# A change to a kernel

A Trainium2 kernel in raw Bass. Each change is traced through the code before it is run; then its result is given, and at the end why.

## The inputs

From the reference program:

~~~python
kernel_name = 'mk_metaformer_d2_conv_nchw512_r4_37a0b8'
~~~

The reference program's inputs, by name, type and shape:

~~~text
x: float32 [16, 128, 32, 32]
L0_conv_conv_w: float32 [128, 8, 3, 3]
L0_conv_bn1_gamma: float32 [128]
L0_conv_bn1_beta: float32 [128]
L0_conv_bn2_gamma: float32 [128]
L0_conv_bn2_beta: float32 [128]
L0_conv_prelu_a: float32 [128]
L0_ffn_W_router: float32 [128, 8]
L0_ffn_W1: float32 [8, 128, 512]
L0_ffn_b1: float32 [8, 512]
L0_ffn_W2: float32 [8, 512, 128]
L0_ffn_b2: float32 [8, 128]
L1_conv_w_v: float32 [16, 16, 8]
L1_conv_w1: float32 [8, 16, 8]
L1_conv_gn_gamma: float32 [64]
L1_conv_gn_beta: float32 [64]
L1_conv_w2: float32 [9, 8]
L1_conv_b2: float32 [9]
L1_ffn_gate_w: float32 [16, 128]
L1_ffn_gate_b: float32 [16]
L1_ffn_w1: float32 [16, 128, 64]
L1_ffn_w3: float32 [16, 128, 64]
L1_ffn_w2: float32 [16, 64, 128]
~~~

## The kernel

This version passes the check below. Parts that the changes do not touch are left out, as marked.

~~~python
from collections import namedtuple
from contextlib import ExitStack, contextmanager
import numpy as np
import concourse.bass as bass
from concourse import mybir
from concourse.alu_op_type import AluOpType as ALU
ACT = mybir.ActivationFunctionType
AX = mybir.AxisListType
F32, F16, BF16 = mybir.dt.float32, mybir.dt.float16, mybir.dt.bfloat16
I32, U32 = mybir.dt.int32, mybir.dt.uint32
IMAGES, C, SIDE = 16, 128, 32
PIX = SIDE * SIDE
TOKENS = IMAGES * PIX
HALF = 512
P = 128
TILES = TOKENS // P
FLIGHT = 4
TPI = PIX // P
PAD = SIDE + 2
GROUP_IN = 8
TAPS = 9
E0, H0 = 8, 512
KM = H0 // P
PAIRS = E0 * (E0 - 1) // 2
SLOT = P
# ... lines 26 to 32 stand in the diff
CMID, G8 = 8, 8
E1, M1, CAP = 16, 64, 256
TOP_G = 4
SCALE1 = 2.5
G1 = 8
BLOCK = 512
BT, BLOCKS = BLOCK // P, TOKENS // BLOCK
FIRST_BLOCKS = 4
FIRST_IMAGES = FIRST_BLOCKS * BLOCK // PIX
STEPS1 = 19
CLEARED1 = 4
UNIT1 = BLOCK // 2
WSCALE = 32.0
POOL_TAPS = 7
POOL_ADDS, OWN_ADDS = POOL_TAPS - 1, TAPS - POOL_TAPS - 1
WCOLS = 4 * H0 + C
EPS_C, EPS = 1e-6, 1e-5
REGION = TOKENS + SLOT
UNITS, UNIT_TILES = TOKENS // HALF, HALF // P
SPAN_UNITS = (2, 2, 2, 3, 3, 4, 4, 4, 4, 4)
SPANS, SPAN = len(SPAN_UNITS), max(SPAN_UNITS) * UNIT_TILES
SPAN_FIRST = [sum(SPAN_UNITS[:c]) for c in range(SPANS)]
SPAN_OF = [c for c in range(SPANS) for _ in range(SPAN_UNITS[c])]
ROW_UNITS, SENT_SETS = 12, 5
EARLY = 7
BASE_AT = {8 + 2 * e: e for e in range(E0)}
ROUND_AT = {n: e for e, n in enumerate((9, 11, 13, 15, 19, 23, 27, 29))}
BIAS_AT = 30
PERMS = ((0, 1, 2, 3, 4, 5, 6, 7), (3, 0, 1, 2, 5, 6, 7, 4), (2, 3, 0, 1, 6, 7, 4, 5), (1, 2, 3, 0, 7, 4, 5, 6),
         (4, 5, 6, 7, 0, 1, 2, 3), (5, 6, 7, 4, 3, 0, 1, 2), (6, 7, 4, 5, 2, 3, 0, 1), (7, 4, 5, 6, 1, 2, 3, 0))
PAIR_LIST = [(a, b) for a in range(E0) for b in range(a + 1, E0)]
@contextmanager
def by_two(engine, start, end):
    with engine.Fori(start // 2, end // 2) as i:
        yield i * 2
@contextmanager
def maybe_loop(engine, start, end):
    with engine.If(start < end):
        with engine.Fori(start, end) as i:
            yield i
def wait_apart(engine, sem, value, passed):
    engine.wait_ge(sem, value)
    engine.sem_inc(passed, 1)
def image(buf, n):
    return buf[:, bass.ds(n * PIX, PIX)]
# ... lines 78 to 98 left out
            dve.memset(env.ones32[:, :], 1.0).then_inc(cast, 1)
            dve.wait_ge(cast, 7)
def chain(engine, sem):
    count = [0]
    def link(instruction):
        count[0] += 1
        instruction.then_inc(sem, 1)
        engine.wait_ge(sem, count[0])
    return link
def phase_norm0(nc, env, a):
    X, Y = env.X, env.Y
    with ExitStack() as ctx:
        sem = lambda n: ctx.enter_context(nc.semaphore(n))
        loaded = [sem(f"n0_loaded{q}") for q in range(2)]
        cent_ready, sq_ready, var_ready = sem("n0_cent_ready"), sem("n0_sq_ready"), sem("n0_var_ready")
        ln_ready, rstd_ready, norm_free = sem("n0_ln_ready"), sem("n0_rstd_ready"), sem("n0_norm_free")
        zeroed, stats = sem("n0_zeroed"), sem("n0_stats")
        sq = [ctx.enter_context(nc.sbuf_tensor(f"n0_sq{k}", [P, HALF], F32)) for k in range(FLIGHT)]
        rs = [ctx.enter_context(nc.sbuf_tensor(f"n0_rs{k}", [P, HALF], F32)) for k in range(FLIGHT)]
        bank = lambda i: env.psum[i // 2][:, i % 2 * HALF:(i % 2 + 1) * HALF]
        cent, var = [bank(k) for k in range(FLIGHT)], [bank(FLIGHT + k) for k in range(FLIGHT)]
        units = TOKENS // HALF
        half = lambda buf, n: buf[:, bass.ds(n * HALF, HALF)]
        block = ctx.enter_context(nc.Block())
        def each(engine, body):
            with engine.Fori(0, units // FLIGHT - 1) as i:
                for k in range(FLIGHT):
                    body(i, k, False)
            for k in range(FLIGHT):
                body(units // FLIGHT - 1, k, True)
        @block.sync
        def _(sp):
            for q in range(2):
                sp.dma_start(image(X, q), a["x"][:, q, :]).then_inc(loaded[q], 16)
            with by_two(sp, 2, IMAGES) as n:
                for q in range(2):
                    sp.wait_ge(loaded[q], n * 8)
                    sp.dma_start(image(X, n + q), a["x"][:, bass.ds(n + q, 1), :]).then_inc(loaded[q], 16)
# ... lines 137 to 143 stand in the diff
            def center(i, k):
                pe.wait_ge(loaded[k // 2], i * 16 + 16)
                pe.wait_ge(norm_free, i * FLIGHT + k + 1)
                pe.matmul(cent[k], env.cen[:, :], half(X, i * FLIGHT + k), start=True, stop=True).then_inc(cent_ready, 1)
            def unit(i, k, last):
                pe.wait_ge(sq_ready, i * FLIGHT + k + 1)
                pe.matmul(var[k], env.avg[:, :], sq[k][:, :], start=True, stop=True).then_inc(var_ready, 1)
                if k == 0:
                    center(i, 3)
                elif not last:
                    center(i + 1, k - 1)
            for k in range(3):
                center(0, k)
            each(pe, unit)
        @block.scalar
        def _(act):
            def square(n, k):
                act.wait_ge(cent_ready, n + 1)
                act.activation(sq[k][:, :], cent[k], ACT.Square).then_inc(sq_ready, 1)
            def unit(i, k, last):
                n = i * FLIGHT + k
                if not last or k < 2:
                    square(n + 2, (k + 2) % FLIGHT)
                act.wait_ge(var_ready, n + 1)
                act.activation(rs[k][:, :], var[k], ACT.Ln, bias=env.eps[:, 0:1], scale=1.0).then_inc(ln_ready, 1)
                act.wait_ge(ln_ready, n + 1)
                act.activation(rs[k][:, :], rs[k][:, :], ACT.Exp, scale=-0.5).then_inc(rstd_ready, 1)
            act.preload_act_table_set("natural_log_exp_and_others")
            for k in range(2):
                square(k, k)
            each(act, unit)
        @block.vector
        def _(dve):
            dve.sem_inc(norm_free, FLIGHT)
            def unit(i, k, last):
                n = i * FLIGHT + k
                dve.wait_ge(rstd_ready, n + 1)
                dve.tensor_tensor(half(Y, n), cent[k], rs[k][:, :], ALU.mult).then_inc(norm_free, 1)
                dve.wait_ge(norm_free, n + FLIGHT + 1)
                dve.bn_stats(env.bnst[:, bass.ds(n * 6, 6)], half(Y, n)).then_inc(stats, 1)
            each(dve, unit)
            dve.wait_ge(stats, units)
def phase_conv(nc, env, a):
    Y, CONV, par = env.Y, env.CONV, env.par
    with ExitStack() as ctx:
        sem = lambda n: ctx.enter_context(nc.semaphore(n))
# ... lines 190 to 212 left out
        def _(dve):
# ... lines 214 to 240 left out
            with dve.Fori(0, IMAGES) as n_:
                dve.wait_ge(evac_free, n_ + 3)
                for h in range(2):
                    dve.bn_stats(env.bnst[:, bass.ds(n_ * 12 + h * 6, 6)],
                                 CONV[:, bass.ds(n_ * PIX + h * HALF, HALF)]).then_inc(stats, 1)
# ... lines 246 to 257 left out
        def _(act):
            link = chain(act, asteps)
            act.preload_act_table_set("natural_log_exp_and_others")
            act.sem_inc(evac_free, 2)
# ... lines 262 to 273 left out
            def evacuate(n, q):
                act.wait_ge(conv_ready, n + 1)
                act.activation(image(CONV, n), env.psum[2 + q][:, :], ACT.Copy).then_inc(evac_free, 1)
# ... lines 277 to 294 left out
        @block.tensor
        def _(pe):
            pe.wait_ge(w_spread, TAPS)
            for k in range(TAPS):
                mm = pe.matmul(env.psum[k // 8][:, (k % 8) * P:(k % 8 + 1) * P], spread[:, k, :], env.idb[:, :],
                               start=True, stop=True)
                if k in (7, TAPS - 1):
                    mm.then_inc(w_turned, 1)
            pe.wait_ge(w_ready, 2)
            with by_two(pe, 0, IMAGES) as n:
                for q in range(2):
                    pe.wait_ge(sign_ready, n + q + 1)
                    pe.wait_ge(evac_free, n + q + 1)
                    for h in range(2):
                        for k in range(TAPS):
                            dy, dx = divmod(k, 3)
                            mm = pe.matmul(env.psum[2 + q][:, h * HALF:(h + 1) * HALF], taps[:, k, :],
                                           padded[q][:, h * 16 + dy:h * 16 + dy + 16, dx:dx + SIDE],
                                           start=(k == 0), stop=(k == TAPS - 1))
                    mm.then_inc(conv_ready, 1)
Programs = namedtuple("Programs", "sync gpsimd tensor scalar vector")
def experts0(nc, env, ctx, tables, low_weights, early_rows, all_rows, pad):
    W, Y = env.weights, env.Y
    sem = lambda n: ctx.enter_context(nc.semaphore(n))
    taken = [0]
    def view(cols, dtype=F32):
        size = cols if dtype in (F32, U32) else cols // 2
        first, taken[0] = taken[0], taken[0] + size
        part = Y[:, first:first + size]
        return part if dtype is F32 else part.bitcast(dtype)
    landed = [sem(f"m0_landed{k}") for k in range(RING // 2)]
    rows_ready, turned, x_ready, xl_ready = sem("m0_rows_ready"), sem("m0_turned"), sem("m0_x_ready"), sem("m0_xl_ready")
    h_ready, hi_ready, h_split, y_ready = ([sem(f"m0_{n}{e}") for e in range(2)] for n in ("h_ready", "hi_ready", "h_split", "y_ready"))
    part_ready, out_ready, result_free = (sem(f"m0_{n}") for n in ("part_ready", "out_ready", "result_free"))
    stored, ready = [sem(f"m0_stored{k}") for k in range(LANDINGS)], sem("m0_ready")
    rows = view(RING * ROW).rearrange("p (k c) -> p k c", k=RING)
    halves = rows[:, :, :].rearrange("p k c -> p (k c)").bitcast(F16).rearrange("p (k c) -> p k c", k=RING)
    idh = view(P, F16)
# ... lines 333 to 339 stand in the diff
    part_cols = [slice(h * H0 // 2, (h + 1) * H0 // 2) for h in range(2)]
    at = lambda i: bass.ds(i % RING, 1)
    gate = lambda i, g: rows[:, at(i), C + g:C + g + 1].rearrange("p k c -> p (k c)")
    count = lambda engine, k, low, high: engine.value_load(env.totals[0:1, k:k + 1], min_val=low, max_val=high)
    def experts_sync(sp):
        def group(j, pads):
            def announce(k):
                sp.wait_ge(landed[k % (RING // 2)], j * 32 + (16 if k < RING // 2 else 32))
                sp.sem_inc(rows_ready, 1)
# ... lines 349 to 355 stand in the diff
                for p in pads[k]:
                    pad(sp, p)
            announce(RING - 1)
        sp.wait_ge(tables, 1)
        groups = count(sp, 1, ENTRIES // RING, ROW_TABLE // RING)
        early = count(sp, 3, PAIRS // RING, MAX_TILES // RING)
        early_rows(sp)
        group(0, [[]] * RING)
        group(1, [[p for p in range(PAIRS) if p * RING // PAIRS == k] for k in range(RING)])
        with sp.Fori(2, early) as j:
            group(j, [[]] * RING)
        all_rows(sp)
        with sp.Fori(early, groups) as j:
            group(j, [[]] * RING)
    def experts_gpsimd(pool):
        pool.wait_ge(tables, 1)
# ... lines 372 to 378 stand in the diff
                pool.sem_inc(result_free, 1)
            elif not isinstance(j, int):
                pool.wait_ge(stored[(k - 2) % LANDINGS], j * (16 * OUTS // LANDINGS))
                pool.sem_inc(result_free, 1)
        groups = count(pool, 2, ENTRIES // OUTS, MAX_TILES // OUTS + 1)
        for k in range(OUTS):
            send(0, k)
        with pool.Fori(1, groups) as j:
            for k in range(OUTS):
                send(j, k)
        pool.sem_inc(result_free, OUTS)
        for k in range(LANDINGS):
            pool.wait_ge(stored[k], groups * (16 * OUTS // LANDINGS))
    def experts_tensor(pe):
        def turn_rows(i):
            pe.wait_ge(rows_ready, i + 1)
            pe.wait_ge(x_ready, i + 1)
            pe.wait_ge(xl_ready, i + 1)
            for part_ in range(2):
                mm = pe.matmul(turn[part_],
                               halves[:, at(i), part_ * C:(part_ + 1) * C].rearrange("p k c -> p (k c)"), idh[:, :], start=True, stop=True)
            mm.then_inc(turned, 1)
        def up(i, e, expert):
            w = W[:, expert * WCOLS:(expert + 1) * WCOLS]
            pe.wait_ge(x_ready, i + 2)
            for m in range(KM):
                if m % 2 == 0:
                    pe.wait_ge(h_split[e], i * 2 + m // 2 + 1)
                out = hidden[e][m // 2][:, m % 2 * P:(m % 2 + 1) * P]
                high, low = w[:, m * P:(m + 1) * P], w[:, H0 + m * P:H0 + (m + 1) * P]
                pe.matmul(out, high, xh, start=True, stop=False)
                pe.matmul(out, low, xh, start=False, stop=False)
                if m == 0:
                    pe.wait_ge(xl_ready, i + 2)
                mm = pe.matmul(out, high, xl, start=False, stop=True)
                if m % 2 == 1:
                    mm.then_inc(h_ready[e], 1)
        def down(i, e, expert):
# ... lines 417 to 420 left out
            else:
                pe.wait_ge(out_ready, i + RING)
# ... lines 423 to 440 left out
        pe.sem_inc(part_ready, 1)
# ... lines 442 to 455 left out
    def experts_scalar(act):
        def take(i):
# ... lines 458 to 460 left out
            act.activation(xh[0:C - 1, :], turn[0][0:C - 1, :], ACT.Copy).then_inc(x_ready, 1)
# ... lines 462 to 469 left out
        act.sem_inc(x_ready, 1)
# ... lines 471 to 474 left out
        total = count(act, 0, ENTRIES, MAX_TILES)
        with act.Fori(0, total) as i:
            high(i + 1, 0)
            act.wait_ge(y_ready[0], i * 2 + 2)
            act.wait_ge(out_ready, i + RING)
            act.activation(part[:, :], y[0], ACT.Copy, scale=gate(i, 0)).then_inc(part_ready, 1)
            take(i + 2)
            high(i + 1, 1)
    def experts_vector(dve):
        dve.tensor_copy(idh[:, :], env.idf[:, :]).then_inc(ready, 1)
        dve.memset(x[96:P, 0, :], 1.0).then_inc(ready, 1)
        dve.memset(x[96:P, 1, :], 0.0).then_inc(ready, 1)
        for e in range(2):
            dve.sem_inc(h_split[e], 2)
        dve.sem_inc(out_ready, RING)
        dve.wait_ge(ready, 3)
        dve.sem_inc(xl_ready, 1)
        def take(i):
            dve.wait_ge(turned, i + 1)
            if not isinstance(i, int) or i > 0:
                dve.wait_ge(h_ready[1], i * 2)
            dve.tensor_copy(xl[0:C - 1, :], turn[1][0:C - 1, :]).then_inc(xl_ready, 1)
        def low(i, e, h):
            cols = part_cols[h]
            dve.wait_ge(hi_ready[e], i * 2 + h + 1)
            dve.scalar_tensor_tensor(hl[e][:, cols], hidden[e][h], 0.0, hh[e][:, cols], ALU.max, ALU.subtract).then_inc(h_split[e], 1)
        take(0)
        for e in range(2):
            for h in range(2):
                low(0, e, h)
        take(1)
        total = count(dve, 0, ENTRIES, MAX_TILES)
        with dve.Fori(0, total) as i:
            low(i + 1, 0, 0)
            take(i + 2)
            low(i + 1, 0, 1)
            low(i + 1, 1, 0)
            low(i + 1, 1, 1)
            dve.wait_ge(y_ready[1], i * 2 + 2)
# ... lines 514 to 526 stand in the diff
    with ExitStack() as ctx:
        sem = lambda n: ctx.enter_context(nc.semaphore(n))
        sb = lambda n, s, d=F32: ctx.enter_context(nc.sbuf_tensor(n, s, d))
        wr_loaded, wr_turned, mats_ready, coef = sem("t0_wr_loaded"), sem("t0_wr_turned"), sem("t0_mats_ready"), sem("t0_coef")
        sum_ready, relu_ready, mixed, x_ready = sem("t0_sum_ready"), sem("t0_relu_ready"), sem("t0_mixed"), sem("t0_x_ready")
        rows_ready, sq_ready, ln_ready, rstd_ready, scaled = (sem(f"t0_{x}") for x in
            ("rows_ready", "sq_ready", "ln_ready", "rstd_ready", "scaled"))
        normed, taken, steps = sem("t0_normed"), sem("t0_taken"), sem("t0_steps")
        hot_ready, prefix_ready, gap_ready, exp_ready = (sem(f"r0_{x}") for x in ("hot_ready", "prefix_ready", "gap_ready", "exp_ready"))
        routed, summed, counted, ends_ready = sem("r0_routed"), sem("r0_summed"), sem("r0_counted"), sem("r0_ends_ready")
        sent, padded = [sem(f"d0_sent{k}") for k in range(SENT_SETS)], [sem(f"d0_padded{k}") for k in range(2)]
        tables = sem("r0_tables")
        w_loaded, based, high, low = sem("w0_loaded"), sem("w0_based"), sem("w0_high"), sem("w0_low")
        wr, both = sb("t0_wr", [P, E0]), sb("t0_both", [P, C + E0])
        mix_u, mix_r = sb("t0_mix_u", [P, P]), sb("t0_mix_r", [P, P])
        edge = sb("t0_edge", [P, 2])
        u = [sb(f"t0_u{k}", [P, HALF]) for k in range(2)]
        r = [sb(f"t0_r{k}", [P, HALF]) for k in range(2)]
        rows = sb("d0_rows", [P, ROW_UNITS * UNIT_TILES, ROW])
        sq, var, rstd = sb("t0_sq", [P, UNIT_TILES, C]), sb("t0_var", [P, UNIT_TILES]), sb("t0_rstd", [P, UNIT_TILES])
        l, hit, l2 = (sb(f"r0_{x}", [P, SPAN, E0]) for x in ("l", "hit", "l2"))
        hot = sb("r0_hot", [P, SPAN, PAIRS], BF16)
        seen, seen_early, full = sb("r0_seen", [P, PAIRS]), sb("r0_seen_early", [P, PAIRS]), sb("r0_full", [P, PAIRS])
        v = {k: sb(f"r0_{k}", [P, SPAN])[:, :] for k in
             ("top1", "top2", "rev1", "rev2", "gap", "ex", "g1", "g2", "swap", "hi", "lo", "pid", "rank")}
        spent = [k[:, :, :].rearrange("p t e -> p (t e)") for k in (l, hit, l2)]
        start, tiles, cumt, delta = (spent[i][:, k * ENTRIES:(k + 1) * ENTRIES] for i, k in ((0, 0), (0, 1), (1, 0), (2, 0)))
        whole = spent[2][:, ENTRIES:2 * ENTRIES].bitcast(I32)
        words, ends = spent[1][0:1, ENTRIES:ENTRIES + ENTRIES // 2], sb("r0_ends", [1, PAIRS], I32)
        last_row = Y[:, 0:E0 * H0]
        raw = Y[:, E0 * H0:E0 * 3 * H0].rearrange("p (e n) -> p e n", e=E0)
        rest0 = E0 * 3 * H0
        b2, rest = (Y[:, rest0 + k * E0 * C:rest0 + (k + 1) * E0 * C] for k in range(2))
        parts = [Y[:, rest0 + (4 + k) * E0 * C // 2:rest0 + (5 + k) * E0 * C // 2].bitcast(BF16) for k in range(3)]
        halves = rows[:, :, :].rearrange("p t c -> p (t c)").bitcast(F16).rearrange("p (t c) -> p t c", t=ROW_UNITS * UNIT_TILES)
        table, table_f = sb("r0_table", [P, 2]), sb("r0_where_from", [P, 2])
        mixture = [env.psum[0][:, k * HALF:(k + 1) * HALF] for k in range(2)]
        turned = env.psum[1:3]
# ... lines 565 to 578 left out
        def span_rows(c):
            first = SPAN_FIRST[c] % ROW_UNITS * UNIT_TILES
            return rows[:, first:first + tiles_in(c), :]
        def slots_of(c):
            return slice(SPAN_FIRST[c] * UNIT_TILES, SPAN_FIRST[c] * UNIT_TILES + tiles_in(c))
# ... lines 584 to 601 left out
        def pad(sp, p):
            if p == 0:
                sp.wait_ge(ends_ready, 1)
            end = sp.value_load(ends[0:1, p:p + 1], min_val=(p + 1) * REGION, max_val=(p + 2) * REGION - SLOT)
            sp.dma_start(env.xg[bass.ds(end, SLOT), :], env.zero[:, :]).then_inc(padded[p % 2], 16)
        experts = experts0(nc, env, ctx, tables, low, early_rows, all_rows, pad)
        @block.sync
        def _(sp):
            sp.dma_start(wr[:, :], a["w_router"]).then_inc(wr_loaded, 16)
            sp.dma_start(env.xg[0:SLOT, :], env.zero[:, :]).then_inc(padded[0], 16)
# ... lines 612 to 622 left out
        def _(pe):
# ... lines 624 to 634 left out
            def turn(n):
# ... lines 636 to 641 left out
                mm.then_inc(rows_ready, 1)
            def ranks(c, part):
                m = tiles_in(c)
                if part == 0:
# ... lines 646 to 650 left out
                for t in range(0, 6) if part == 0 else range(6, m):
                    mm = pe.matmul(prefix[:, (t + 1) * PAIRS:(m + 1) * PAIRS], env.ones16[:, :],
                                   hot[:, t:t + 1, :].broadcast_to([P, m - t, PAIRS]), start=False, stop=(t == m - 1))
                if part == 1:
# ... lines 655 to 657 left out
            for n in range(UNITS):
                turn(n)
                if n + 2 < UNITS:
                    mix(n + 2)
                for part, c in ((0, step_at(n, 2, 2)), (1, step_at(n, 3, 2))):
                    if c is not None:
                        ranks(c, part)
            ranks(SPANS - 1, 0)
            ranks(SPANS - 1, 1)
            pe.wait_ge(counted, 1)
            for k in range(2):
                mm = pe.transpose(turned[0][0:1, k * P:(k + 1) * P], table[:, k:k + 1], env.idf[:, :])
            mm.then_inc(counted, 1)
            experts.tensor(pe)
        @block.scalar
        def _(act):
            act.preload_act_table_set("natural_log_exp_and_others")
            act.wait_ge(coef, 1)
            def positive(n):
                act.wait_ge(sum_ready, n + 1)
                if n >= 2:
                    act.wait_ge(mixed, n - 1)
                act.activation(r[n % 2][:, :], u[n % 2][:, :], ACT.Relu, bias=B2, scale=1.0).then_inc(relu_ready, 1)
            def keep(n):
                act.wait_ge(mixed, n + 1)
                act.activation(half(X, n), mixture[n % 2], ACT.Identity, bias=bias, scale=1.0).then_inc(x_ready, 1)
            def square(n):
                act.wait_ge(rows_ready, n + 1)
                for j in range(UNIT_TILES):
                    act.activation(sq[:, j, :], turned[n % 2][:, place(j):place(j) + C], ACT.Square, accum_out=var[:, j:j + 1]).then_inc(sq_ready, 1)
            def normalize(n):
                act.wait_ge(sq_ready, (n + 1) * UNIT_TILES)
                act.activation(rstd[:, :], var[:, :], ACT.Ln, bias=env.eps[:, 1:2], scale=1.0 / C).then_inc(ln_ready, 1)
                act.wait_ge(ln_ready, n + 1)
                act.activation(rstd[:, :], rstd[:, :], ACT.Exp, scale=-0.5).then_inc(rstd_ready, 1)
                act.wait_ge(rstd_ready, n + 1)
                for j in range(UNIT_TILES):
                    at = turned[n % 2][:, place(j):place(j) + C + E0]
                    act.activation(at, at, ACT.Copy, scale=rstd[:, j:j + 1]).then_inc(scaled, 1)
# ... lines 697 to 703 stand in the diff
                act.wait_ge(gap_ready, c + 1)
                m = tiles_in(c)
                act.activation(v["ex"][:, 0:m], v["gap"][:, 0:m], ACT.Exp).then_inc(exp_ready, 1)
            def round_weights(e):
                act.wait_ge(based, e + 1)
                act.wait_ge(sum_ready, min(UNITS, -(-(e + 1) * WCOLS // HALF)))
                at = e * WCOLS
                act.activation(W[:, at:at + H0], raw[:, e, 0:H0], ACT.Copy, scale=WSCALE).then_inc(high, 1)
                act.activation(W[:, at + 2 * H0:at + 3 * H0], raw[:, e, H0:2 * H0], ACT.Copy, scale=WSCALE).then_inc(high, 1)
            positive(0)
            positive(1)
            keep(0)
            for n in range(UNITS):
                if n + 2 < UNITS:
                    positive(n + 2)
                square(n)
                if n + 1 < UNITS:
                    keep(n + 1)
                c = step_at(n, 2, 2)
                if c is not None:
                    shares(c)
                normalize(n)
                if n in ROUND_AT:
                    round_weights(ROUND_AT[n])
            shares(SPANS - 1)
            experts.scalar(act)
        @block.vector
        def _(dve):
            link = chain(dve, steps)
            dve.memset(seen[:, :], 0.0).then_inc(summed, 1)
            dve.tensor_scalar(mix_u[:, :], env.idf[:, :], alpha, None, ALU.mult).then_inc(mats_ready, 1)
            link(dve.tensor_scalar(rest_alpha, alpha, -1.0, 1.0, ALU.mult, ALU.add))
            dve.tensor_scalar(mix_r[:, :], env.idf[:, :], rest_alpha, None, ALU.mult).then_inc(mats_ready, 1)
            dve.tensor_tensor(bias, alpha, B2, ALU.mult).then_inc(coef, 1)
            def residual(n):
                if n >= 2:
                    dve.wait_ge(mixed, n - 1)
# ... lines 741 to 766 left out
            def pair(c):
# ... lines 768 to 774 left out
                link(dve.tensor_scalar(w["pid"], w["lo"], -1.0, float(E0), ALU.mult, ALU.add))
                link(dve.scalar_tensor_tensor(w["pid"], w["lo"], float(E0 - 1), w["pid"], ALU.add, ALU.mult))
# ... lines 777 to 781 left out
            def share(c):
# ... lines 783 to 785 left out
                tail = lambda g: span_rows(c)[:, :, C + g]
# ... lines 787 to 794 left out
            def route(c):
# ... lines 796 to 803 left out
                dve.scalar_tensor_tensor(env.slot[:, slots_of(c)], w["pid"], float(REGION), w["rank"], ALU.mult, ALU.add)\
# ... lines 805 to 832 left out
            dve.tensor_copy(both[:, 0:C], env.cen[:, :]).then_inc(mats_ready, 1)
            residual(2)
            for n in range(UNITS):
                if n > 0:
                    scores(n - 1)
                if n + 3 < UNITS:
                    residual(n + 3)
                for step, long_step, short_step in ((choose, 1, 1), (pair, 2, 1), (share, 3, 2), (route, 4, 2)):
                    c = step_at(n, long_step, short_step)
                    if c is not None:
                        step(c)
                if n in BASE_AT:
                    base(BASE_AT[n])
                if n - 1 in ROUND_AT:
                    low_weights(ROUND_AT[n - 1])
                if n == BIAS_AT:
                    bias_parts()
            scores(UNITS - 1)
            choose(SPANS - 1)
            pair(SPANS - 1)
            share(SPANS - 1)
            bias_rows()
            route(SPANS - 1)
            dve.wait_ge(summed, SPANS + 1)
            dve.scalar_tensor_tensor(ends[:, :], env.pair_no[0:1, :], float(REGION), seen[0:1, :], ALU.mult, ALU.add).then_inc(ends_ready, 1)
            first_pass, second_pass = slice(0, PAIRS), slice(PAIRS, ENTRIES)
            dve.tensor_scalar(tiles[:, first_pass], seen_early[:, :], float(SLOT), None, ALU.max)
            link(dve.tensor_scalar(tiles[:, second_pass], seen[:, :], float(SLOT - 1), float(SLOT), ALU.add, ALU.max))
            link(dve.tensor_copy(whole, tiles))
            link(dve.tensor_scalar(whole, whole, SLOT.bit_length() - 1, None, ALU.arith_shift_right))
            link(dve.tensor_copy(tiles, whole))
            link(dve.scalar_tensor_tensor(full[:, :], seen_early[:, :], float(SLOT), tiles[:, first_pass], ALU.is_ge, ALU.mult))
            link(dve.tensor_tensor(tiles[:, second_pass], tiles[:, second_pass], full[:, :], ALU.subtract))
            link(dve.tensor_scalar(tiles[:, second_pass], tiles[:, second_pass], 1.0, None, ALU.max))
            link(dve.tensor_tensor_scan(cumt, tiles, env.eps[:, 2:3].broadcast_to([P, ENTRIES]), 0.0, ALU.add, ALU.add))
            two = lambda x: x[0:1, :].rearrange("p (a b) -> p a b", b=2)
            link(dve.scalar_tensor_tensor(words, two(cumt)[:, :, 0], float(FIELD + 1), two(tiles)[:, :, 0], ALU.mult, ALU.subtract))
            link(dve.scalar_tensor_tensor(words, two(cumt)[:, :, 1], float(FIELD ** 2), words, ALU.mult, ALU.add))
            link(dve.tensor_scalar(env.words[:, :], words, -float(FIELD ** 2 + FIELD), None, ALU.add))
            total = cumt[:, ENTRIES - 1:ENTRIES]
            dve.tensor_copy(env.totals[:, 0:1], total[0:1, :])
            dve.tensor_scalar(env.totals[:, 1:2], total[0:1, :], float(RING + 1), None, ALU.add)
            dve.tensor_scalar(env.totals[:, 2:3], total[0:1, :], float(OUTS - 1), None, ALU.add)
            link(dve.tensor_copy(env.totals[:, 3:4], cumt[0:1, PAIRS - 1:PAIRS]))
            link(dve.tensor_scalar(env.totals[:, 1:4], env.totals[:, 1:4], RING.bit_length() - 1, None, ALU.arith_shift_right))
            link(dve.tensor_tensor(tiles, cumt, tiles, ALU.subtract))
            link(dve.tensor_scalar(start[:, first_pass], env.pair_no, float(REGION), None, ALU.mult))
            link(dve.scalar_tensor_tensor(start[:, second_pass], full[:, :], float(SLOT), start[:, first_pass], ALU.mult, ALU.add))
            link(dve.scalar_tensor_tensor(start[:, first_pass], seen_early[:, :], float(SLOT), start[:, first_pass], ALU.is_ge, ALU.mult))
            link(dve.scalar_tensor_tensor(start, tiles, -float(SLOT), start, ALU.mult, ALU.add))
            dve.tensor_copy(delta[:, 0:1], start[:, 0:1])
            link(dve.tensor_tensor(delta[:, 1:ENTRIES], start[:, 1:ENTRIES], start[:, 0:ENTRIES - 1], ALU.subtract))
            for k in range(2):
                link(dve.tensor_scalar(table_f[:, k:k + 1], env.lane, float(k * P), None, ALU.add))
# ... lines 887 to 896 stand in the diff
        @block.gpsimd
        def _(pool):
            for c in range(SPANS):
                pool.wait_ge(normed, SPAN_FIRST[c] + SPAN_UNITS[c])
                wait_apart(pool, routed, c + 1, env.passed)
                for t in range(tiles_in(c)):
                    at = SPAN_FIRST[c] * UNIT_TILES + t
                    pool.indirect_dma_start(env.xg, bass.IndirectOffsetOnAxis(ap=env.slot[:, at:at + 1], axis=0),
                                            span_rows(c)[:, t, :], None).then_inc(sent[c % SENT_SETS], 16)
            experts.gpsimd(pool)
def phase_involution(nc, env, a, out):
    X, par = env.X, env.par
    with ExitStack() as ctx:
        names = ("gathered0 gathered1 turned x_added cent_ready sq_ready var_ready ln_ready rstd_ready y_ready t_ready v_ready "
                 "padded_ready e2_ready group_ready group_taken gvar_ready gln_ready grstd_ready gain_ready coef_ready "
                 "tf_ready relu_ready split_ready tap_ready product_ready summed pool_summed pool_joined own_joined w_loaded w_ready border sent").split()
        S = {n: ctx.enter_context(nc.semaphore(f"iv_{n}")) for n in names}
        sb = lambda n, s, d=F32: ctx.enter_context(nc.sbuf_tensor(f"iv_{n}", s, d))
        wv, w1, gavg = sb("wv", [P, C]), sb("w1", [P, P]), sb("gavg", [P, P])
        w2, w2b, gn = sb("w2", [P, TAPS, P]), sb("w2b", [P, TAPS]), sb("gn", [P, 2])
        wa, wb = sb("wa", [P, TAPS, P], F16), sb("wb", [P, TAPS, P], F16)
        got = [sb(f"got{q}", [P, TPI, C]) for q in range(2)]
        sq, rs, y = (sb(n, [P, PIX]) for n in ("sq", "rs", "y"))
        unread = [sb(f"unread{k}", [P, PIX], F16) for k in range(2)]
        ct = [sb(f"ct{q}", [P, PIX], F16) for q in range(2)]
        xv = [sb(f"xv{q}", [P, PAD, PAD]) for q in range(2)]
        pool_part = [sb(f"pool_part{k}", [P, SIDE, SIDE]) for k in range(POOL_TAPS)]
        pool_sum = [sb(f"pool_sum{q}", [P, SIDE, SIDE]) for q in range(2)]
        own_part = sb("own_part", [P, SIDE, SIDE])
        own_sum = [sb(f"own_sum{q}", [P, SIDE, SIDE]) for q in range(2)]
        t = sb("t", [P, 32])
        D = env.psum
        cent = [D[1][:, HALF:PIX], D[1][:, 0:HALF]]
        halves = [slice(0, HALF), slice(HALF, PIX)]
        tap_out = lambda q, k: D[2 + (q * TAPS + k) % 2]
        grid = lambda ap: ap.rearrange("p (h w) -> p h w", w=SIDE)
        loads = [(wv[:, :], a["w_v"]), (w1[:, :], a["w1_d4"]), (gavg[:, :], a["k_groups"]), (w2[:, :, :], a["w2_taps"]),
                 (w2b[:, :], a["b2_taps"]), (gn[:, :], a["gn"])]
# ... lines 935 to 943 left out
        def half(buf, n, h):
            return buf[:, bass.ds(n * PIX + h * HALF, HALF)]
        @block.sync
        def _(sp):
            def load(n, q):
                sp.dma_start(got[q][:, :, :], env.yt[bass.ds(n * PIX, PIX), :].rearrange("(k p) c -> p k c", p=P))\
# ... lines 950 to 953 left out
            def send(n):
                sp.wait_ge(S["own_joined"], n * 16 + 16)
                sp.dma_start(out[:, bass.ds(n * PIX, PIX)], image(X, n)).then_inc(S["sent"], 16)
# ... lines 957 to 1002 left out
        def _(pe):
# ... lines 1004 to 1044 left out
            def rows(n):
# ... lines 1046 to 1081 left out
            rows(0)
# ... lines 1083 to 1089 left out
            rows(1)
# ... lines 1091 to 1093 left out
        def _(act):
# ... lines 1095 to 1098 left out
            def rstd(n, h):
                j, part = n * 2 + h + 1, rs[:, halves[h]]
                act.wait_ge(S["var_ready"], j)
                act.wait_ge(S["y_ready"], j)
                act.activation(part, D[0][:, halves[h]], ACT.Ln, bias=env.eps[:, 0:1], scale=1.0).then_inc(S["ln_ready"], 1)
                act.wait_ge(S["ln_ready"], j)
                act.activation(part, part, ACT.Exp, scale=-0.5).then_inc(S["rstd_ready"], 1)
            def values(n, q):
                if not isinstance(n, int) or n > 0:
                    act.wait_ge(S["product_ready"], n * TAPS - TAPS + 2)
                for h in range(2):
                    act.wait_ge(S["v_ready"], n * 2 + h + 1)
                    act.activation(xv[q][:, 1 + 16 * h:17 + 16 * h, 1:1 + SIDE], D[1][:, halves[h]].rearrange("p (h w) -> p h w", w=SIDE),
                                   ACT.Copy).then_inc(S["padded_ready"], 1)
            def moments(n):
                act.wait_ge(S["t_ready"], n + 1)
                act.activation(unread[0][:, :], D[0][:, :], ACT.Copy, scale=1.0 / PIX, accum_out=t[:, 0:1]).then_inc(S["e2_ready"], 1)
                act.activation(unread[1][:, :], D[0][:, :], ACT.Square, scale=PIX ** -0.5, accum_out=t[:, 1:2]).then_inc(S["e2_ready"], 1)
            def coefficients(n):
                act.wait_ge(S["group_ready"], n + 1)
                act.activation(t[:, 4:6], D[1][:, 0:2], ACT.Copy, scale=-1.0).then_inc(S["group_taken"], 1)
# ... lines 1120 to 1126 left out
                act.activation(t[:, 10:11], t[:, 9:10], ACT.Copy, scale=gn[:, 0:1]).then_inc(S["gain_ready"], 1)
                act.wait_ge(S["gain_ready"], n + 1)
                act.activation(t[:, 11:12], t[:, 4:5], ACT.Identity, bias=gn[:, 1:2], scale=t[:, 10:11]).then_inc(S["coef_ready"], 1)
            def relu(n, q):
# ... lines 1131 to 1133 left out
                act.activation(ct[q][:, :], D[0][:, :], ACT.Copy).then_inc(S["relu_ready"], 1)
# ... lines 1135 to 1157 left out
        def _(dve):
            dve.sem_inc(S["y_ready"], 2)
            dve.sem_inc(S["split_ready"], 1)
            dve.sem_inc(S["product_ready"], 2)
# ... lines 1162 to 1214 left out
def phase_gate1(nc, env, a):
    X, XN, WT = env.X, env.XN, env.WT
    with ExitStack() as ctx:
# ... lines 1218 to 1229 left out
        total, taken, room, need = sb("total", [P, BT]), sb("taken", [P, G1]), sb("room", [P, G1]), sb("need", [P, G1])
# ... lines 1231 to 1241 left out
        def cols(buf, n):
            return buf[:, bass.ds(n * BLOCK, BLOCK)]
        def blocks(engine, body, last=None):
            with engine.Fori(0, 2) as r:
                engine.wait_ge(S["ends_ready"], r + 1)
                end = engine.value_load(ends[0:1, bass.ds(r, 1)], min_val=FIRST_BLOCKS // 2, max_val=BLOCKS // 2)
# ... lines 1248 to 1265 left out
        def _(pe):
# ... lines 1267 to 1272 left out
            def gate(n, q):
                pe.wait_ge(S["xn_ready"], n + 3)
                pe.wait_ge(S["ex_ready"], n + 1)
                for s in range(BT):
                    mm = pe.matmul(logits[q][:, s * E1:(s + 1) * E1], xs[q][:, s * P:(s + 1) * P], gate_w[:, :],
                                   start=True, stop=True)
                mm.then_inc(S["logits_ready"], 1)
# ... lines 1280 to 1296 left out
            def body(n, q):
# ... lines 1298 to 1300 left out
                gate(n + 1, 1 - q)
                turn_weights(n)
            pe.sem_inc(S["w_turned"], 1)
# ... lines 1304 to 1306 left out
            gate(0, 0)
            blocks(pe, body)
        @block.scalar
        def _(act):
            act.preload_act_table_set("natural_log_exp_and_others")
            act.sem_inc(S["wt_ready"], 1)
            act.sem_inc(S["kept"], 2)
            act.sem_inc(S["ex_ready"], 2)
            def norm(n, q):
# ... lines 1316 to 1322 left out
                act.activation(cols(XN, n % BLOCKS), xs[q][:, :], ACT.Copy).then_inc(S["kept"], 1)
# ... lines 1324 to 1327 left out
            def take_weights(n):
                act.wait_ge(S["w_turned"], n + 2)
                act.activation(cols(WT, n), turned, ACT.Copy).then_inc(S["wt_ready"], 1)
# ... lines 1331 to 1336 left out
        def _(dve):
            dve.sem_inc(S["ranked"], 2)
            dve.sem_inc(S["xn_ready"], 2)
# ... lines 1340 to 1347 left out
            def select(n, q):
# ... lines 1349 to 1365 left out
                dve.tensor_scalar(sel[:, :, :], place[:, :, :], float(TOP_G), None, ALU.is_lt).then_inc(S["sel_ready"], 1)
                dve.wait_ge(S["sel_ready"], n + 1)
                step(n, 9, dve.tensor_tensor(masked[:, :, :, :], scores[q][:, :, :, :], wide(sel[:, :, :]), ALU.mult))
                step(n, 10, dve.tensor_reduce(total[:, :], masked[:, :, :, :].rearrange("p s g e -> p s (g e)"), AX.X, ALU.add))
                step(n, 11, dve.reciprocal(total[:, :], total[:, :]))
            def weigh(n, q):
                dve.wait_ge(S["rank_ready"], n + 1)
                step(n, 12, dve.scalar_tensor_tensor(keep[:, :, :], rank, float(CAP), total[:, :].unsqueeze(2).broadcast_to([P, BT, G1]),
                                                     ALU.is_lt, ALU.mult))
                step(n, 13, dve.tensor_tensor(taken[:, :], taken[:, :], tot, ALU.add))
                dve.scalar_tensor_tensor(need[:, :], taken[:, :], float(CAP), need[:, :], ALU.is_lt, ALU.add)
# ... lines 1377 to 1384 left out
                dve.sem_inc(S["ranked"], 1)
# ... lines 1386 to 1389 left out
            def decide(r):
                link = lambda j, ins: (ins.then_inc(S["decided"], 1), dve.wait_ge(S["decided"], r * 2 + j))
                link(CLEARED1 + 1, dve.tensor_reduce(least[0:1, 0:1], taken[0:1, :], AX.X, ALU.min))
                link(CLEARED1 + 2, dve.tensor_scalar(least[0:1, 1:2], least[0:1, 0:1], float(CAP), float((BLOCKS - FIRST_BLOCKS) // 2),
                                                     ALU.is_lt, ALU.mult))
                dve.tensor_scalar(ends[0:1, bass.ds(r + 1, 1)], least[0:1, 1:2], float(FIRST_BLOCKS // 2), None, ALU.add)\
# ... lines 1396 to 1407 left out
            link(dve.tensor_scalar(need[:, :], need[:, :], float(BLOCKS), None, ALU.min))
# ... lines 1409 to 1413 left out
def phase_experts1(nc, env, a, out):
    X, XN, WT, served = env.X, env.XN, env.WT, env.served
    with ExitStack() as ctx:
# ... lines 1417 to 1422 left out
        def cols(buf, n, q):
            return buf[:, bass.ds(n * BLOCK + q * UNIT1, UNIT1)]
# ... lines 1425 to 1428 left out
        def _(sp):
# ... lines 1430 to 1432 left out
            with sp.Fori(0, count) as n:
                sp.dma_start(out[:, bass.ds(n * PIX, PIX)], image(X, n)).then_inc(S["sent"], 16)
# ... lines 1435 to 1475 left out
        def _(dve):
            dve.sem_inc(S["x_done"], 2)
            dve.sem_inc(S["down_ready"], 2)
# ... lines 1479 to 1508 left out
def build(nc, a, out):
    env = Env()
    with ExitStack() as ctx:
        sb = lambda n, s, d=F32: ctx.enter_context(nc.sbuf_tensor(n, s, d))
        env.X = sb("X", [P, TOKENS])
        env.cen, env.avg, env.idf = sb("cen", [P, P]), sb("avg", [P, P]), sb("idf", [P, P])
        env.ltri, env.ones16, env.idb = sb("ltri", [P, P], BF16), sb("ones16", [P, P], BF16), sb("idb", [P, P], BF16)
        env.ones32 = sb("ones32", [P, 1])
        env.small = sb("small", [P, SMALL])
        env.mask_group = env.small[:, 0:16]
        env.rev = env.small[:, 16:24]
        env.pair_no = env.small[:, 24:24 + PAIRS]
        env.lane = env.small[:, 52:53]
        env.par, env.eps = sb("par", [P, 9]), sb("eps", [P, 3])
        env.slot, env.totals = sb("slot", [P, TILES], U32), sb("totals", [1, 4], I32)
        env.row_table = sb("row_table", [1, ROW_TABLE], I32)
        env.token_no = env.small[:, SMALL - TILES:SMALL]
        env.words = sb("words", [1, ENTRIES // 2], I32)
        env.zero = sb("zero_row", [P, ROW])
        env.passed = ctx.enter_context(nc.semaphore("passed"))
        env.bnst = sb("bnst", [P, IMAGES * 12])
        env.psum = [ctx.enter_context(nc.psum_tensor(f"ps{i}", [P, 2 * HALF], F32)) for i in range(4)]
        xg = nc.dram_tensor("dispatched", ((PAIRS + 1) * REGION, ROW), F32, kind="Internal").ap()
        yt = nc.dram_tensor("expert_out", (TOKENS, C), F32, kind="Internal").ap()
        env.xg, env.yt = xg, yt
        setup_constants(nc, env, a)
        with ExitStack() as layer0:
            sb0 = lambda n, s, d=F32: layer0.enter_context(nc.sbuf_tensor(n, s, d))
            env.weights = sb0("weights", [P, E0 * WCOLS], F16)
            with ExitStack() as first:
                sb1 = lambda n, s, d=F32: first.enter_context(nc.sbuf_tensor(n, s, d))
                env.Y = sb1("Y", [P, TOKENS])
                env.CONV = env.weights[:, 0:TOKENS].bitcast(BF16)
# ... lines 1542 to 1545 left out
        with ExitStack() as third:
            sb3 = lambda n, s, d=F32: third.enter_context(nc.sbuf_tensor(n, s, d))
            env.XN, env.WT = sb3("XN", [P, TOKENS]), sb3("WT", [P, TOKENS], BF16)
# ... lines 1549 to 1575 left out
def layout(i):
# ... lines 1577 to 1579 left out
    a["chan"] = np.stack([i["L0_conv_bn1_gamma"], i["L0_conv_bn1_beta"], i["L0_conv_bn2_gamma"],
                          i["L0_conv_bn2_beta"], i["L0_conv_prelu_a"]], axis=1)
# ... lines 1582 to 1588 left out
    a["w_moe0"] = np.concatenate([w1, w2], axis=2)
# ... lines 1590 to 1592 left out
    a["w1_d4"] = np.concatenate([d4(i["L1_conv_w1"])] * 2, axis=1)
    a["gn"] = np.concatenate([np.stack([i["L1_conv_gn_gamma"], i["L1_conv_gn_beta"]], axis=1)] * 2)
# ... lines 1595 to 1608 left out
def kernel(**inputs):
# ... lines 1610 to 1615 left out
    out = nc.dram_tensor("out", (P, TOKENS), F32, kind="ExternalOutput").ap()
    build(nc, a, out)
    result = run_bass_kernel_spmd(nc, [arrays], core_ids=[0])
    return result.results[0]["out"].reshape(C, IMAGES, SIDE, SIDE).transpose(1, 0, 2, 3)
~~~

## The check

Each version is built for the chip and then run in the instruction-level simulator with its race detector on. The run must end, and the outputs must be finite and agree with the reference within bounds. A version can fail by a data race, a semaphore race, a deadlock, NaN or inf, wrong values, a read of memory that it has not written, or a refusal by the build. The simulator fills memory that was never written with NaN and refuses most reads of bytes that still belong to an earlier tile. The race detector takes semaphore waits and drains, with what follows from them, as order. Queue order serves between TensorE's matmuls and transposes, except in the row-tile case below; on another engine it does not order a compute instruction's write after an earlier compute instruction's read, whatever the distance. It also counts as data races, when nothing orders them, two engines on one PSUM bank and 32-partition quadrant, reads included; two matmuls from different row tiles of one tiling mode into one bank and quadrant; and two Pool instructions in which different Q7 cores both read or both write the same 16 partitions, the cores being counted from each operand's start partition. A wait on an engine's compute instruction covers its earlier compute instructions. Most reads of SBUF or PSUM bytes last written under another tensor's name are refused, padding included.

## Change 1, to the kernel above

~~~diff
--- before.py
+++ after.py
@@ -26,7 +26,8 @@
 ENTRIES = 2 * PAIRS
 MAX_TILES = TOKENS // SLOT + ENTRIES
 FIELD = 256
-RING, OUTS, LANDINGS = 8, 8, 4
+RING, LANDINGS = 8, 4
+OUTS = RING
 ROW_TABLE = 200
 CARRIED = 3
 ROW = C + CARRIED
@@ -137,7 +138,7 @@
         @block.gpsimd
         def _(pool):
             pool.memset(env.zero[:, 0:ROW - 1], 0.0).then_inc(zeroed, 1)
-            pool.memset(env.zero[:, ROW - 1:ROW], float(TOKENS)).then_inc(zeroed, 1)
+            pool.memset(env.zero[:, ROW - 1:ROW].bitcast(U32), TOKENS).then_inc(zeroed, 1)
             pool.wait_ge(zeroed, 2)
         @block.tensor
         def _(pe):
@@ -333,7 +334,7 @@
     x = view(2 * P, F16).rearrange("p (k c) -> p k c", k=2)
     xh, xl = x[:, 0, :], x[:, 1, :]
     hh, hl = ([view(H0, F16) for e in range(2)] for n in ("hh", "hl"))
-    part, result, token = view(C), view(OUTS * C).rearrange("p (k c) -> p k c", k=OUTS), view(OUTS, U32)
+    part, result = view(C), view(OUTS * C).rearrange("p (k c) -> p k c", k=OUTS)
     hidden = [[env.psum[e][:, h * HALF:h * HALF + H0 // 2] for h in range(2)] for e in range(2)]
     y = [env.psum[2][:, e * HALF:e * HALF + C] for e in range(2)]
     turn = [env.psum[3][:, k * HALF:k * HALF + P] for k in range(2)]
@@ -349,7 +350,7 @@
             for k in range(RING):
                 i = j * RING + k
                 row = sp.value_load(env.row_table[0:1, bass.ds(i, 1)], min_val=0, max_val=(PAIRS + 1) * REGION - SLOT)
-                sp.wait_ge(out_ready, i + 1)
+                sp.wait_ge(result_free, i + 1)
                 sp.dma_start(rows[:, k, :], env.xg[bass.ds(row, SLOT), :]).then_inc(landed[k % (RING // 2)], 16)
                 if k > 0:
                     announce(k - 1)
@@ -372,7 +373,7 @@
         pool.sem_inc(result_free, OUTS)
         def send(j, k):
             wait_apart(pool, out_ready, j * OUTS + k + RING + 1, env.passed)
-            pool.indirect_dma_start(env.yt, bass.IndirectOffsetOnAxis(ap=token[:, k:k + 1], axis=0), result[:, k, :], None,
+            pool.indirect_dma_start(env.yt, bass.IndirectOffsetOnAxis(ap=rows[:, k, C + 2:C + 3].bitcast(U32), axis=0), result[:, k, :], None,
                                     bounds_check=TOKENS - 1, oob_is_err=False).then_inc(stored[k % LANDINGS], 16)
             if k >= 2:
                 pool.wait_ge(stored[(k - 2) % LANDINGS], j * (16 * OUTS // LANDINGS) + 16 * ((k - 2) // LANDINGS + 1))
@@ -514,13 +515,12 @@
             dve.wait_ge(part_ready, i + 2)
             dve.wait_ge(result_free, i + 1)
             out = bass.ds(i % OUTS, 1)
-            dve.tensor_copy(token[:, out], gate(i, 2))
             dve.scalar_tensor_tensor(result[:, out, :].rearrange("p k c -> p (k c)"), y[1], gate(i, 1), part[:, :], ALU.mult, ALU.add)\
                .then_inc(out_ready, 1)
         for k in range(OUTS - 1):
             i = total + k
-            dve.wait_ge(result_free, i + 1)
-            dve.tensor_scalar(token[:, bass.ds(i % OUTS, 1)], env.lane, 0.0, float(TOKENS), ALU.mult, ALU.add).then_inc(out_ready, 1)
+            dve.wait_ge(rows_ready, i + 1)
+            dve.sem_inc(out_ready, 1)
     return Programs(experts_sync, experts_gpsimd, experts_tensor, experts_scalar, experts_vector)
 def phase_tokens0(nc, env, a):
     X, Y, CONV, par, W = env.X, env.Y, env.CONV, env.par, env.weights
@@ -697,7 +697,7 @@
                 c = SPAN_OF[n]
                 if n == SPAN_FIRST[c]:
                     rows_free(act, c)
-                    act.activation(span_rows(c)[:, :, C + 2], env.token_no[:, slots_of(c)], ACT.Copy)
+                    act.activation(span_rows(c)[:, :, C + 2].bitcast(U32), env.token_no[:, slots_of(c)], ACT.Copy)
                 act.wait_ge(scaled, (n + 1) * UNIT_TILES)
                 act.activation(by_bank(rows_of(n)[:, :, 0:C]), tiles_of(n)[:, :, :, 0:C], ACT.Copy).then_inc(normed, 1)
             def shares(c):
@@ -887,10 +887,8 @@
                 link(dve.scalar_tensor_tensor(start, tiles, table_f[:, k:k + 1], delta, ALU.is_le, ALU.mult))
                 link(dve.tensor_reduce(table[:, k:k + 1], start, AX.X, ALU.add))
             link(dve.scalar_tensor_tensor(table[:, :], table_f[:, :], float(SLOT), table[:, :], ALU.mult, ALU.add))
-            link(dve.tensor_scalar(table[:, :], table[:, :], -float(REGION), None, ALU.add))
             link(dve.tensor_scalar(table_f[:, :], table_f[:, :], total, None, ALU.is_lt))
-            link(dve.tensor_tensor(table[:, :], table[:, :], table_f[:, :], ALU.mult))
-            dve.tensor_scalar(table[:, :], table[:, :], float(REGION), None, ALU.add).then_inc(counted, 1)
+            dve.tensor_tensor(table[:, :], table[:, :], table_f[:, :], ALU.mult).then_inc(counted, 1)
             dve.wait_ge(counted, 2)
             dve.tensor_copy(env.row_table[:, :], turned[0][0:1, 0:ROW_TABLE]).then_inc(tables, 1)
             experts.vector(dve)
~~~

### Trace

1. Hunks in order.
   - Constants: `OUTS = RING`, still 8.
   - `env.zero` last column (ROW-1 = 130 = C+2) is written as integer 16384 through a U32 view instead of float 16384.0.
   - `token` (8 U32 columns of Y's view area) is removed.
   - Sync's row load waits on `result_free` instead of `out_ready`, both at i+1.
   - Pool's scatter takes its offsets from `rows[:, k, C + 2:C + 3].bitcast(U32)`.
   - DVE drops the token copy. Its 7-trip tail now waits on `rows_ready` and raises `out_ready` by `sem_inc`.
   - The activation writes column C+2 of dispatched rows as U32.
   - The table drops the -REGION/+REGION pair, so masked entries become 0 instead of REGION.

2. Operands. The Pool memset writes one 4-byte word per partition of SBUF, disjoint from columns 0:130. Both are counted by `zeroed`, waited at 2. The activation converts float token numbers below 2^24 to U32 in SBUF at an aligned 4-byte address. All are legal, and sizes match under bitcast. Does anything still read column C+2 as a number? `gate(i, 2)` is gone. `turn_rows` reads `halves` columns 0:2C in F16, which is fp32 columns 0:C only. So the integer bits reach only the offset operand.

3. Table. For entries at or past `total` the mask gives 0, so `row` = 0. `xg[0:SLOT]` is filled by `sp.dma_start(env.xg[0:SLOT, :], env.zero[:, :])` with token 16384 in every row. `bounds_check=TOKENS - 1, oob_is_err=False` drops those rows, so dummy sends write nothing. Row 0 is inside `min_val=0`. The bodies of `early_rows` and `all_rows`, where `padded` would be waited, are left out. Chained `link` calls still order the remaining DVE steps, and `counted` still receives 1 from the DVE and 1 from the PE.

4. Ring slot reuse. Slot of tile i is i%8, and for send (j,k) i = 8j+k, so `rows[:, k, ...]` is the right slot. When may load i overwrite slot i%8? Pool starts `result_free` at 8. After issuing send s it waits for store s-2 and adds 1. So within the loop `result_free` >= i+1 means store i-8 has fully landed.
   - First trip: i=0..7 need 1..8, met at once.
   - i=8 needs 9, which comes after send 2 and the wait of `stored[0]` >= 16.
   - Middle, i=80: store 72 is complete, needing send 74 issued.

   Send i-8 itself waited for `out_ready` >= i+1, so the old guard on the DVE's gate read (and, through it, `part_ready` and the PE) is carried transitively.

5. Does the later release starve the pipeline? Load i needs out i-6. DVE iteration x = i-6 does `take(x + 2)`, needing row i-4. At that moment sync has issued loads through i-1 and announced through i-2. Row i-4 is announced, leaving two rows of slack. PE's loop body is left out, but the printed consumers need no more. The steady state does not stall.

6. Row supply at the end. How many times does `rows_ready` rise? Only `announce` raises it in the printed code, 8 times per group, and `turn_rows`' wait at i+1 agrees with a count of exactly the landed rows. Groups = (total + RING + 1) >> 3 = (total+9)>>3. The pieces group(0), group(1), Fori(2, early), Fori(early, groups) add to that number. Final `rows_ready` = 8*floor((total+9)/8), which is total+2 rounded up to a multiple of 8. That matches the main loops' need, since the last `take(total + 1)` uses total+2 rows.

7. Row demand of the new tail. `for k in range(OUTS - 1)`: i = total+k, wait `rows_ready` >= i+1. The last trip k=6 needs total+7. By residue, with total = 8m+r:
   - r=0: supply 8m+8, need 8m+7, met.
   - r=1: supply 8m+8, need 8m+8, met.
   - r=2: supply 8m+8, need 8m+9, never met.
   - r=3, 4, 5, 6: supply 8m+8, need 8m+10 to 8m+13, never met.
   - r=7: supply 8m+16, need 8m+14, met.

   Example total=148: (157>>3)=19 groups, 152 rows, and the DVE needs 155. It stops at k=4, waiting for 153. Sync has ended its groups and nothing else raises the semaphore, so the DVE never leaves the phase. The old tail waited on `result_free`, which Pool's final `sem_inc(result_free, OUTS)` lifted high enough for every residue. That lift does not touch `rows_ready`.

8. Is Pool affected? Its sends number 8*ceil(total/8). For r=4 it needs outputs through 8m+7, supplied by k=0..3 with `rows_ready` up to 8m+8. Pool finishes, and only the surplus DVE trips hang.

9. End of the ring for r=0 and r=7. Take r=0: sends end at 8m-1. Pool has waited for stores through 8m-3, so `result_free` = 8m+6. `pool.sem_inc(result_free, OUTS)` follows before the remaining `stored` waits. Load 8m+6 needs 8m+7, so the lift frees it with no wait on store 8m-2, whose offsets lie in the slot being overwritten. Loads run to 8m+7. For r=7, loads 8m+14 and 8m+15 meet sends 8m+6 and 8m+7 alike. This access pair has no completion wait between it; the Trainium skill (DMA: Bandwidth & Descriptors) gives only the completion semaphore as order between DMAs. Formerly the offsets were in `token`, which sync never wrote. For r=2..6 and r=1 loads end at 8m+7, whose slot was last used by store 8m-1, already waited, so no such race occurs.

10. Weighing. `total` depends on the routed counts (about 128 tiles plus partly filled ones), and its residue cannot be read from the page. Five of eight residues stop the DVE in the tail, two open a ring overwrite race, and one is clean. The likeliest result is a hang at `dve.wait_ge(rows_ready, i + 1)`, with a data race second. The fault forecast is a deadlock.

Verdict before the run: it deadlocks (chance of passing: 17 in 100).

### Result

The version failed with a semaphore race.

~~~text
SemaphoreRace: Pool (I-16877) waits for semaphore $183 m0_out_ready >= 153, which can be met by DVE (I-16349) (incremented it to 153) and also by DVE (I-16363) (incremented it to 154): on hardware the wait may pass after either.
~~~

## Trying a fix

Pool I-16877, the scatter's wait, wants `m0_out_ready` >= 153. DVE I-16349 raises it to 153 and DVE I-16363 to 154. With `RING` = 8 first, 153 is likely the last result of total = 145 tiles, counted when `scalar_tensor_tensor` completes. The change made the tail a bare `dve.sem_inc(out_ready, 1)` behind `rows_ready` only, so the sequencer's increment may come before that completion. The repair must order it after: a wait for `i + RING` does so where the slip arises. Two neighbouring slips are mended too. Step 7's shortage needs ceil((total + 7) / 8) groups, (total + 14) >> 3. Step 9's overwrite comes from lifting `result_free` before the final `stored` waits, so the lift moves behind them.

~~~diff
--- before.py
+++ after.py
@@ -388,7 +388,7 @@
             for k in range(OUTS):
                 send(j, k)
-        pool.sem_inc(result_free, OUTS)
         for k in range(LANDINGS):
             pool.wait_ge(stored[k], groups * (16 * OUTS // LANDINGS))
+        pool.sem_inc(result_free, OUTS)
     def experts_tensor(pe):
         def turn_rows(i):
@@ -521,4 +521,5 @@
             i = total + k
             dve.wait_ge(rows_ready, i + 1)
+            dve.wait_ge(out_ready, i + RING)
             dve.sem_inc(out_ready, 1)
     return Programs(experts_sync, experts_gpsimd, experts_tensor, experts_scalar, experts_vector)
@@ -872,5 +873,5 @@
             total = cumt[:, ENTRIES - 1:ENTRIES]
             dve.tensor_copy(env.totals[:, 0:1], total[0:1, :])
-            dve.tensor_scalar(env.totals[:, 1:2], total[0:1, :], float(RING + 1), None, ALU.add)
+            dve.tensor_scalar(env.totals[:, 1:2], total[0:1, :], float(2 * RING - 2), None, ALU.add)
             dve.tensor_scalar(env.totals[:, 2:3], total[0:1, :], float(OUTS - 1), None, ALU.add)
             link(dve.tensor_copy(env.totals[:, 3:4], cumt[0:1, PAIRS - 1:PAIRS]))
~~~

The new wait puts the 154 increment after the completion that gives 153, and later trips find their count already met. At total = 145 there are still 19 groups, 152 rows, exactly what the tail needs. At most 24 groups, 192 rows, fit `ROW_TABLE`. Pool's last sends need no row behind the moved lift, so it closes no cycle. The remaining risk is a fault in left-out lines or in the U32 token column that the race hid. Chance of passing: 84 in 100.

The patched version passed the check.

The run confirms that the reported race is gone; the patched version was not run on a chip. The patch cures it and keeps the change: after the tail's first trip the wait for `i + RING` is already met and orders nothing more. Likely total = 145 gives 19 groups before and after, so neither the group count nor the moved lift was tested. Except at residue 1, the moved lift makes the last two loads wait for the last stores.

## Why change 1 failed

The deciding rule is in the Trainium skill's PSUM page: semaphore ops run on the sequencer, which waits for earlier engine instructions to be dispatched, not completed. The old tail was safe because its increments hung on completing DVE instructions, behind the last `scalar_tensor_tensor`. A chip could be harmed too: Pool could scatter a stale or partly written result for the last tile (not run).

The trace in hindsight. The omission is in steps 7 and 8. They treated `dve.sem_inc(out_ready, 1)` only as a count and never asked whether it could precede the completion of the instruction before it. The removed `.then_inc` and the bare `sem_inc` in the same hunk show it, and this race exists for every total. Step 4's last sentence rests on the same assumption: for send total-1, `out_ready` >= total+8 no longer proves that the DVE has finished its gate read, so the old guard is not carried for the last tile.

Step 7's arithmetic holds, and its total=148 was only an example. Likely total = 145 has residue 1, which that step lists as met, so no hang. Step 10 ranked the hang first by counting residues, while the race that was reported does not depend on the residue. Its count of one clean residue is therefore false: residue 1 has neither the hang nor the overwrite, but it has this race.

By the code, the hang for residues 2 to 6 was real in the failing version. The patched version removes it, since 8*floor((total+14)/8) is at least total+7. Step 9's overwrite holds as well. The larger supply alone would have spread it to residues 0 and 2 to 7; the lift behind the `stored` waits closes it for all of them. Those residues are not run.

To carry over. Where a bare `sem_inc` follows engine instructions that raise the same semaphore on completion, its place in the program does not put it after those completions. For each wait that counts one of them but not the bare increment, check that the bare increment is ordered after the completions that the wait counts, for example by a wait on the last of them, or after the wait itself.
